# A change to a kernel

A Trainium2 kernel in raw Bass. Each change is traced through the code before it is run; then its result is given, and at the end why.

## The inputs

The reference program's inputs, by name, type and shape:

~~~text
x: float32 [8, 128, 128]
ctx_1024: float32 [8, 128, 128]
g_xattn: float32 [1]
g_ffn: float32 [1]
L0_xattn_Wq: float32 [128, 128]
L0_xattn_bq: float32 [128]
L0_xattn_Wk: float32 [128, 128]
L0_xattn_bk: float32 [128]
L0_xattn_Wv: float32 [128, 128]
L0_xattn_bv: float32 [128]
L0_xattn_Wo: float32 [128, 128]
L0_xattn_bo: float32 [128]
L0_ffn_gate_w: float32 [16, 128]
L0_ffn_gate_bias: float32 [16]
L0_ffn_w1: float32 [16, 96, 128]
L0_ffn_w2: float32 [16, 128, 96]
L0_ffn_w3: float32 [16, 96, 128]
L0_ffn_ws1: float32 [96, 128]
L0_ffn_ws2: float32 [128, 96]
L0_ffn_ws3: float32 [96, 128]
~~~

## The kernel

This version passes the check below. Parts that the changes do not touch are left out, as marked.

~~~python
from contextlib import ExitStack
import numpy as np
import concourse.bass as bass
from concourse import mybir
F32 = mybir.dt.float32
F32R = mybir.dt.float32r
BF16 = mybir.dt.bfloat16
ALU = mybir.AluOpType
ACT = mybir.ActivationFunctionType
AX_X = mybir.AxisListType.X
B, S, D = 8, 128, 128
H = 16
DK = D // H
NT = B * S
# ... lines 15 to 20 stand in the diff
TOP_G, TOP_E = 2, 4
SCALE = 2.5
EPS = 1e-5
PARTS = 3
SLOTS = {"q": (0, 0, 0, 1, 1, 2), "k": (0, 1, 2, 0, 1, 0)}
NS = len(SLOTS["q"])
KROWS = NS * DK
MROWS = KROWS + PARTS
NBLK = NE * NI // 128 + 1
SENT, MASKED, TAKEN = -3e38, -1e38, 3e38
def rows_of(k):
    return (NE * NI, NE * NI + NI) if k == 0 else ((k - 1) * 128, k * 128)
def flamingo(nc, x, k_pack, ctxT1, w_pack, vectors, w13T, w2T, out):
    with ExitStack() as stack:
        def sb(name, shape, dt=F32):
# ... lines 36 to 43 stand in the diff
        xb_sb = sb("xb_sb", [128, B, D])
        xn_sb = sb("xn_sb", [128, B, D])
# ... lines 46 to 52 stand in the diff
        gb_sb, gates = vec_sb[:, 2 * D:2 * D + NE], vec_sb[:, 2 * D + NE:2 * D + NE + 2]
        tg = sb("tg", [128, 2])
        w13_sb = sb("w13_sb", [128, 2, NE * NI + NI])
        w13hi = sb("w13hi", [128, 2, NE * NI + NI], F32R)
        w13lo = sb("w13lo", [128, 2, NE * NI + NI], F32R)
# ... lines 58 to 66 stand in the diff
        PT = sb("PT", [128, 2, H, S])
        negmax = sb("negmax", [128, 2, HP])
        maxrest = sb("maxrest", [128, 2, HP])
        maxpart = sb("maxpart", [128, 2, PARTS, HP], BF16)
        mT_sb = sb("mT_sb", [2 * PARTS * HP, 2, S], BF16)
        OA = sb("OA", [128, 4 * S])
        rden = sb("rden", [128, H])
        on_sb = sb("on_sb", [128, H, DK])
        onT = sb("onT", [128, S])
        stats = sb("stats", [128, B, 6])
        mv = sb("mv", [128, B, 2])
        lnv, rstd = sb("lnv", [128, B]), sb("rstd", [128, B])
        nt = sb("nt", [128, 3, B])
        x2T = sb("x2T", [128, HT])
        x2hi = [sb(f"x2hi{h}", [128, HT], F32R) for h in range(NHALF)]
        x2lo = [sb(f"x2lo{h}", [128, HT], F32R) for h in range(NHALF)]
        eneg = sb("eneg", [128, HB, NE])
        score = sb("score", [128, HB, NE])
# ... lines 85 to 90 left out
        masked = sb("masked", [128, HB, NE + TOP_E])
        top8 = sb("top8", [128, HB, 8])
        taken = sb("taken", [128, HB, NE + TOP_E])
        wsel = sb("wsel", [128, HB, NE])
        wsum = sb("wsum", [128, 3, HB])
        comb = sb("comb", [128, HB, NE])
        combrest = sb("combrest", [128, HB, NE])
        combpart = sb("combpart", [128, HB, PARTS, NE], BF16)
        combT = [sb(f"combT{h}", [PARTS * NE, HT], BF16) for h in range(NHALF)]
        sel = sb("sel", [PARTS * NE, NE, NI], BF16)
        hact = PT[:, 0, 0:12, :].rearrange("p (i c) q -> p i (c q)", i=3)
        silu = PT[:, 1, 0:8, :].rearrange("p (i c) q -> p i (c q)", i=2)
        su = PT[:, 1, 8:16, :].rearrange("p (i c) q -> p i (c q)", i=2)
# ... lines 104 to 111 stand in the diff
        ident_ready, bident_ready, consts = sem("ident_ready"), sem("bident_ready"), sem("consts")
        vpad_ready, kones = sem("vpad_ready"), sem("kones")
        xb_ready, sel_ready, wsplit = sem("xb_ready"), sem("sel_ready"), sem("wsplit")
        pool_step, dve_step = sem("pool_step"), sem("dve_step")
# ... lines 116 to 123 stand in the diff
        s1_done, max_read = sem("s1_done"), sem("max_read")
        parts_done, mt_done, mt_copied = sem("parts_done"), sem("mt_done"), sem("mt_copied")
        m_in = [sem("m_in0"), sem("m_in1")]
        s2_done, exp_done, pv_done, oa_ready = (sem("s2_done"), sem("exp_done"), sem("pv_done"),
                                                sem("oa_ready"))
        ot_done, on_ready, onT_done, onT_ready = (sem("ot_done"), sem("on_ready"), sem("onT_done"),
                                                  sem("onT_ready"))
        wo_done, x2_done = sem("wo_done"), sem("x2_done")
        x2T_ps, x2T_copied, x2hi_ready, x2lo_ready = (sem("x2T_ps"), sem("x2T_copied"),
                                                      sem("x2hi_ready"), sem("x2lo_ready"))
        logit_done, eneg_ready, comb_ready = sem("logit_done"), sem("eneg_ready"), sem("comb_ready")
        combT_ps, combT_ready = sem("combT_ps"), sem("combT_ready")
        g_done, u_done, c_done = sem("g_done"), sem("u_done"), sem("c_done")
        silu_done, u_read, h_done = sem("silu_done"), sem("u_read"), sem("h_done")
        hhi_done, hlo_done, hy_done = sem("hhi_done"), sem("hlo_done"), sem("hy_done")
# ... lines 139 to 150 stand in the diff
            return s - s // NBLK
        def wait_u_read(eng, s):
            if s >= 0 and s % NBLK:
# ... lines 154 to 185 stand in the diff
                for ph in range(2):
                    n = PARTS * HP
                    sp.dma_start(QS[h][64 * ph + KROWS:64 * ph + MROWS, :, ts],
                                 mT_sb[n * ph:n * ph + n, b % 2, :]).then_inc(m_in[b % 2], 16)
            for h in range(NHALF):
                sp.wait_ge(out_ready, h + 1)
                sp.dma_start(out[HB * h:HB * h + HB].rearrange("b s d -> s b d"),
                             o_sb[:, HB * h:HB * h + HB, :]).then_inc(out_sent, 16)
            sp.wait_ge(out_sent, 16 * NHALF)
        @block.gpsimd
        def _(pool):
            steps = [0]
            def step(ins):
                steps[0] += 1
                ins.then_inc(pool_step, 1)
                pool.wait_ge(pool_step, steps[0])
            step(pool.memset(identF[:, :], 0.0))
            pool.affine_select(out=identF[:, :], in_=identF[:, :], compare_op=ALU.not_equal, fill=1.0,
                               base=0, pattern=[[-1, 128]], channel_multiplier=1).then_inc(ident_ready, 1)
            pool.memset(KS[1][:, :, :].bitcast(F32), ONES2).then_inc(kones, 1)
            pool.wait_ge(ident_ready, 1)
            pool.tensor_copy(identB[:, :], identF[:, :]).then_inc(bident_ready, 1)
            step(pool.memset(v_pad[:, :, :, :], 0.0))
            pool.memset(v_pad[:, :, :, DK:DK + 1], 1.0).then_inc(vpad_ready, 1)
            pool.memset(masked[:, :, NE:NE + TOP_E], SENT).then_inc(consts, 1)
# ... lines 211 to 214 left out
            pool.wait_ge(vec_in, 16)
            pool.wait_ge(tanh_ready, 1)
            step(pool.tensor_scalar(bo_sb, bo_sb, tg[:, 0:1], None, ALU.mult))
            pool.wait_ge(x0_in, 16)
            pool.wait_ge(x1_in, 16)
            pool.tensor_tensor(xb_sb[:, :, :], x_sb[:, :, :],
# ... lines 221 to 227 stand in the diff
            step(pool.memset(sel[:, :, :], 0.0))
            for p in range(PARTS):
                ins = pool.affine_select(out=sel[:, :, :], in_=sel[:, :, :], compare_op=ALU.not_equal,
                                         fill=1.0, base=-NE * p, pattern=[[-1, NE], [0, NI]],
                                         channel_multiplier=1)
                if p < PARTS - 1:
                    step(ins)
                else:
                    ins.then_inc(sel_ready, 1)
            pool.wait_ge(w2_in, 32)
            pool.tensor_copy(w2hi[0:NI, 0, :], w2_sb[0:NI, 0, :])
            step(pool.tensor_copy(w2hi[:, 1:NBLK, :], w2_sb[:, 1:NBLK, :]))
            pool.tensor_tensor(w2lo[0:NI, 0, :], w2_sb[0:NI, 0, :], w2hi[0:NI, 0, :].bitcast(F32),
                               ALU.subtract)
            pool.tensor_tensor(w2lo[:, 1:NBLK, :], w2_sb[:, 1:NBLK, :],
                               w2hi[:, 1:NBLK, :].bitcast(F32), ALU.subtract).then_inc(wsplit, 1)
            def low_x2(h):
                pool.wait_ge(x2T_copied, h + 1)
                pool.wait_ge(x2hi_ready, h + 1)
                pool.tensor_tensor(x2lo[h][:, :], x2T[:, :], x2hi[h][:, :].bitcast(F32),
                                   ALU.subtract).then_inc(x2lo_ready, 1)
            low_x2(0)
            for s in range(2 * NBLK):
                r = rows_of(s % NBLK)
# ... lines 252 to 255 left out
                pool.tensor_tensor(hlo[0:n, s % 3, :], hact[0:n, s % 3, :],
                                   hhi[0:n, s % 3, :].bitcast(F32), ALU.subtract).then_inc(hlo_done, 1)
                if s == X2T_AT + 1:
                    low_x2(1)
        @block.scalar
        def _(act):
# ... lines 262 to 298 stand in the diff
            def move_maxima(b):
                act.wait_ge(mt_done, b + 1)
                if b >= 2:
                    act.wait_ge(m_in[b % 2], 32 * (b // 2))
                act.activation(mT_sb[:, b % 2, :], mT_ps, ACT.Copy).then_inc(mt_copied, 1)
            def exponentials(b, c):
                act.wait_ge(s2_done, 2 * b + c + 1)
                if b >= 2 and c == 0:
                    act.wait_ge(pv_done, b - 1)
                act.activation(PT[:, b % 2, :, :].rearrange("k (p h) q -> k p h q", p=2)
                               [:, :, 4 * c:4 * c + 4, :].rearrange("k p h q -> k p (h q)"),
                               ps[:, S2B:S2B + 2, :], ACT.Exp, scale=DK ** -0.5).then_inc(exp_done, 1)
            def move_values(b):
# ... lines 312 to 314 left out
                act.activation(OA[:, :], bank(OB), ACT.Copy).then_inc(oa_ready, 1)
            def move_onT(b):
                act.wait_ge(onT_done, b + 1)
                if b:
                    act.wait_ge(wo_done, b)
                act.activation(onT[:, :], bank(OB, S), ACT.Copy).then_inc(onT_ready, 1)
            def move_x2T(h):
                act.wait_ge(x2T_ps, h + 1)
                act.activation(x2hi[h][:, :], bank(MB), ACT.Copy).then_inc(x2hi_ready, 1)
# ... lines 324 to 326 left out
                act.activation(x2T[:, :], bank(MB), ACT.Copy).then_inc(x2T_copied, 1)
            def sigmoid_exp(h):
                act.wait_ge(logit_done, h + 1)
                act.activation(eneg[:, :, :], ps[:, MB, 0:HB * NE].rearrange("p (t e) -> p t e", e=NE),
                               ACT.Exp, scale=-1.0).then_inc(eneg_ready, 1)
            def move_combT(h):
                act.wait_ge(combT_ps, h + 1)
                act.activation(combT[h][:, :], combT_bank, ACT.Copy).then_inc(combT_ready, 1)
            for i in range(B + 3):
                if 1 <= i <= B:
# ... lines 337 to 354 stand in the diff
                n = r[1] - r[0]
                act.wait_ge(g_done, s + 1)
                wait_u_read(act, s - 2)
                act.activation(silu[0:n, s % 2, :], ps[0:n, GB + s % 2, :],
                               ACT.Silu).then_inc(silu_done, 1)
            def high_h(s):
                r = rows_of(s % NBLK)
# ... lines 362 to 365 left out
                act.activation(hhi[0:n, s % 3, :], hact[0:n, s % 3, :], ACT.Copy).then_inc(hhi_done, 1)
            def move_yT(h):
                act.wait_ge(hy_done, NBLK * (h + 1))
                if h:
                    act.wait_ge(y_ps, h)
                act.activation(yT[:, :], bank(YB), ACT.Copy).then_inc(yT_ready, 1)
            for s in range(2 * NBLK):
# ... lines 373 to 383 left out
                if s == NBLK + DOWN_LAG:
                    move_yT(0)
            high_h(2 * NBLK - 1)
            move_yT(1)
        @block.vector
        def _(dve):
            steps = [0]
            def step(ins):
                steps[0] += 1
                ins.then_inc(dve_step, 1)
                dve.wait_ge(dve_step, steps[0])
            dve.memset(KS[0][:, :, :].bitcast(F32), ONES2).then_inc(kones, 1)
            def ln_stats(src, b):
                return dve.bn_stats(stats[:, b, :], src[:, b, :])
            def ln_variance(cols):
                for b in range(cols.start, cols.stop):
# ... lines 400 to 439 stand in the diff
            def ln_all_stats(cols):
                for b in range(cols.start, cols.stop):
                    ins = ln_stats(x_sb, b)
# ... lines 443 to 467 stand in the diff
                if b:
                    dve.wait_ge(mt_done, b)
                step(dve.tensor_copy(maxpart[:, :, 0, :], negmax[:, :, :]))
                step(dve.tensor_tensor(maxrest[:, :, :], negmax[:, :, :], maxpart[:, :, 0, :],
                                       ALU.subtract))
                step(dve.tensor_copy(maxpart[:, :, 1, :], maxrest[:, :, :]))
                dve.tensor_tensor(maxpart[:, :, 2, :], maxrest[:, :, :], maxpart[:, :, 1, :],
                                  ALU.subtract).then_inc(parts_done, 1)
            def normalize(b):
                o = bank(TB).rearrange("q (h r) -> q h r", r=32)
# ... lines 478 to 480 left out
                step(dve.reciprocal(rden[:, :], o[:, :, DK]))
                if b:
                    dve.wait_ge(onT_done, b)
                dve.tensor_tensor(on_sb[:, :, :], o[:, :, 0:DK],
                                  rden[:, :].unsqueeze(2).broadcast_to([128, H, DK]),
                                  ALU.mult).then_inc(on_ready, 1)
            def residual(b):
# ... lines 488 to 494 stand in the diff
            def route_scores(h):
                dve.wait_ge(eneg_ready, h + 1)
                step(dve.tensor_scalar(eneg[:, :, :], eneg[:, :, :], 1.0, None, ALU.add))
                step(dve.reciprocal(score[:, :, :], eneg[:, :, :]))
                step(dve.tensor_tensor(biased[:, :, :], score[:, :, :],
                                       gb_sb.unsqueeze(1).broadcast_to([128, HB, NE]), ALU.add))
# ... lines 501 to 508 left out
                step(dve.tensor_tensor(gtop[:, 4, :], gtop[:, 0, :], gtop[:, 3, :], ALU.add))
            def route_groups():
                gs = gtop[:, 4, :].rearrange("p (t g) -> p t g", g=NG)
                other = gs.unsqueeze(2).broadcast_to([128, HB, NG, NG])
# ... lines 513 to 528 left out
            def route_top():
                for t in range(HB):
                    ins = dve.max(top8[:, t, :], masked[:, t, :])
                step(ins)
                step(dve.memset(top8[:, :, TOP_E:8], SENT))
                for t in range(HB):
                    ins = dve.match_replace(taken[:, t, :], top8[:, t, :], masked[:, t, :], TAKEN)
                step(ins)
            def route_weights(h):
                step(dve.scalar_tensor_tensor(wsel[:, :, :], taken[:, :, 0:NE], TAKEN / 2,
                                              score[:, :, :], ALU.is_ge, ALU.mult))
                step(dve.tensor_reduce(wsum[:, 0, :], wsel[:, :, :], AX_X, ALU.add))
                step(dve.tensor_scalar(wsum[:, 1, :], wsum[:, 0, :], 1e-20, None, ALU.add))
                step(dve.reciprocal(wsum[:, 2, :], wsum[:, 1, :]))
                step(dve.scalar_tensor_tensor(comb[:, :, :], wsel[:, :, :], SCALE,
                                              wsum[:, 2, :].unsqueeze(2).broadcast_to([128, HB, NE]),
# ... lines 545 to 547 left out
                step(dve.tensor_copy(combpart[:, :, 0, :], comb[:, :, :]))
                step(dve.tensor_tensor(combrest[:, :, :], comb[:, :, :], combpart[:, :, 0, :],
                                       ALU.subtract))
# ... lines 551 to 572 stand in the diff
                    route_groups()
                if i == HB + 5:
# ... lines 575 to 581 stand in the diff
                n = r[1] - r[0]
                dve.wait_ge(silu_done, s + 1)
                dve.wait_ge(u_done, s + 1)
# ... lines 585 to 587 left out
                if k == 0:
                    dve.tensor_tensor(hact[0:n, s % 3, :], silu[0:n, s % 2, :], ps[0:n, UB + s % 2, :],
                                      ALU.mult).then_inc(h_done, 1)
                else:
                    if s >= 2:
                        dve.wait_ge(h_done, s - 1)
                    dve.tensor_tensor(su[:, s % 2, :], silu[:, s % 2, :], ps[:, UB + s % 2, :],
# ... lines 595 to 597 left out
                    dve.tensor_tensor(hact[:, s % 3, :], su[:, s % 2, :], ps[:, CB + s % 2, :],
                                      ALU.mult).then_inc(h_done, 1)
            def finish(h):
                dve.wait_ge(y_ps, h + 1)
                dve.scalar_tensor_tensor(o_sb[:, HB * h:HB * h + HB, :].rearrange("p b d -> p (b d)"),
                                         bank(MB), tg[:, 1:2],
                                         x2_sb[:, HB * h:HB * h + HB, :].rearrange("p b d -> p (b d)"),
                                         ALU.mult, ALU.add).then_inc(out_ready, 1)
            for s in range(2 * NBLK):
# ... lines 607 to 615 left out
                if s == NBLK + DOWN_LAG + 1:
                    finish(0)
            finish(1)
        @block.tensor
        def _(pe):
# ... lines 621 to 673 stand in the diff
                    pe.wait_ge(exp_done, n)
                for i in range(4):
                    for ph in range(2):
                        hp = 4 * c + i
                        rows = slice(64 * ph, 64 * ph + MROWS)
                        ins = matmul(ps[:, S2B + ph, i * S:(i + 1) * S], KS[h][rows, hp, ts],
                                     QS[h][rows, hp, ts])
                ins.then_inc(s2_done, 1)
            def transpose_maxima(b):
# ... lines 683 to 689 stand in the diff
                    pe.wait_ge(on_ready, b - 2)
                pe.transpose(mT_ps, maxpart[:, :, :, :].rearrange("q p r h -> q (p r h)"),
                             identB[:, :]).then_inc(mt_done, 1)
            def values(b):
                pe.wait_ge(exp_done, 2 * b + 2)
# ... lines 695 to 701 stand in the diff
                        ins = matmul(ps[32 * j:32 * j + 32, OB, g * S:(g + 1) * S],
                                     v_pad[:, b, head, :], PT[:, b % 2, head, :])
                ins.then_inc(pv_done, 1)
            def transpose_values(b):
                pe.wait_ge(oa_ready, b + 1)
                pe.wait_ge(mt_copied, min(b + 3, B))
                if b:
                    pe.wait_ge(on_ready, b)
                for g in range(4):
                    ins = pe.transpose(ps[:, TB, g * S:(g + 1) * S], OA[:, g * S:(g + 1) * S],
                                       identF[:, :])
                ins.then_inc(ot_done, 1)
            def transpose_normalized(b):
                pe.wait_ge(on_ready, b + 1)
                pe.transpose(bank(OB, S), on_sb[:, :, :].rearrange("q h d -> q (h d)"),
# ... lines 717 to 725 stand in the diff
                for b in range(HB * h, HB * h + HB):
                    pe.wait_ge(xn_ready, B + b + 1)
                    ins = pe.transpose(ps[:, MB, (b % HB) * S:(b % HB + 1) * S], xn_sb[:, b, :],
                                       identF[:, :])
                ins.then_inc(x2T_ps, 1)
            def logits(h):
                pe.wait_ge(x2T_copied, h + 1)
                pe.wait_ge(x2hi_ready, h + 1)
                for t in range(HB):
                    ins = matmul(ps[:, MB, t * NE:(t + 1) * NE], x2T[:, t * S:(t + 1) * S], gw_sb)
                ins.then_inc(logit_done, 1)
            def transpose_comb(h):
                pe.wait_ge(comb_ready, h + 1)
                for t in range(HB):
# ... lines 740 to 768 stand in the diff
                return matmul(o, wlo, hi, start=False, stop=stop)
            def up(s):
                h, k = divmod(s, NBLK)
                r = rows_of(k)
                n = r[1] - r[0]
                cols = slice(*r)
# ... lines 775 to 780 left out
                split_product(ps[0:n, GB + s % 2, :], w13hi[:, 0, cols], w13lo[:, 0, cols],
                              x2hi[h][:, :], x2lo[h][:, :]).then_inc(g_done, 1)
                wait_u_read(pe, s - 2)
                split_product(ps[0:n, UB + s % 2, :], w13hi[:, 1, cols], w13lo[:, 1, cols],
# ... lines 785 to 796 left out
            def down(s):
# ... lines 798 to 806 left out
                split_product(bank(YB), w2hi[0:n, k, :], w2lo[0:n, k, :], hhi[0:n, s % 3, :],
                              hlo[0:n, s % 3, :], start=(k == 0), stop=(k == NBLK - 1)).then_inc(hy_done, 1)
            def transpose_y(h):
# ... lines 810 to 812 left out
                for t in range(HB):
                    ins = pe.transpose(ps[:, MB, t * D:(t + 1) * D], yT[:, t * S:(t + 1) * S],
                                       identF[:, :])
                ins.then_inc(y_ps, 1)
            for s in range(2 * NBLK + DOWN_LAG):
                if s < 2 * NBLK:
# ... lines 819 to 825 left out
                if s == COMBT_AT:
                    transpose_comb(1)
                if s == NBLK + DOWN_LAG + 1:
# ... lines 829 to 834 stand in the diff
           L0_xattn_Wv, L0_xattn_bv, L0_xattn_Wo, L0_xattn_bo, L0_ffn_gate_w, L0_ffn_gate_bias,
           L0_ffn_w1, L0_ffn_w2, L0_ffn_w3, L0_ffn_ws1, L0_ffn_ws2, L0_ffn_ws3):
    import concourse.bacc as bacc
    from concourse.bass_utils import run_bass_kernel_spmd
    def column(a):
        return np.asarray(a).reshape(D, 1)
    def side_by_side(*arrays):
        return np.ascontiguousarray(np.concatenate([np.asarray(a) for a in arrays], -1))
    def features_first(w, shared):
        return np.concatenate([np.asarray(w).reshape(NE * NI, D), np.asarray(shared)], 0).T
    ctxT = np.asarray(ctx_1024).reshape(NT, D).T
    w2 = np.transpose(np.asarray(L0_ffn_w2), (0, 2, 1)).reshape(NE * NI, D)
    w1, w3 = features_first(L0_ffn_w1, L0_ffn_ws1), features_first(L0_ffn_w3, L0_ffn_ws3)
# ... lines 848 to 855 stand in the diff
        "w13T": np.ascontiguousarray(np.stack([w1, w3], 1)),
        "w2T": np.ascontiguousarray(np.concatenate([w2, np.asarray(L0_ffn_ws2).T], 0)),
    }
    nc = bacc.Bacc("TRN2", target_bir_lowering=False, num_devices=1)
    args = [nc.dram_tensor(f"in_{n}", a.shape, mybir.dt.from_np(a.dtype), kind="ExternalInput").ap()
            for n, a in arrays.items()]
    out = nc.dram_tensor("out", (B, S, D), F32, kind="ExternalOutput").ap()
# ... lines 863 to 865 left out
~~~

## The check

Each version is built for the chip and then run in the instruction-level simulator with its race detector on. The run must end, and the outputs must be finite and agree with the reference within bounds. A version can fail by a data race, a semaphore race, a deadlock, NaN or inf, wrong values, a read of memory that it has not written, or a refusal by the build. The simulator fills memory that was never written with NaN and refuses most reads of bytes that still belong to an earlier tile.

## Change 1, to the kernel above

~~~diff
--- before.py
+++ after.py
@@ -15,6 +15,9 @@
 NHALF = 2
 HB = B // NHALF
 HT = NT // NHALF
+QT = NT // 4
+NQ = NT // QT
+QB = QT // S
 HP = H // 2
 NE, NI, NG = 16, 96, 4
 EG = NE // NG
@@ -36,8 +39,8 @@
             return stack.enter_context(nc.sbuf_tensor(name, shape, dt))
         def sem(name):
             return stack.enter_context(nc.semaphore(name))
-        k_sb = sb("k_sb", [128, D + 2 + HT])
-        ctx1_sb = sb("ctx1_sb", [128, HT])
+        k_sb = sb("k_sb", [128, D + 2 + QT])
+        ctx1_sb = sb("ctx1_sb", [128, NT - QT])
         w_sb = sb("w_sb", [128, 3 * D + NE])
         vec_sb = sb("vec_sb", [128, 2 * D + NE + 2])
         x_sb = sb("x_sb", [128, B, D])
@@ -46,7 +49,6 @@
         xnT = sb("xnT", [128, NT])
         x2_sb = sb("x2_sb", [128, B, D])
         wk_sb, bk_sb, bq_sb = k_sb[:, 0:D], k_sb[:, D:D + 1], k_sb[:, D + 1:D + 2]
-        ctx_sb = [k_sb[:, D + 2:D + 2 + HT], ctx1_sb[:, :]]
         wq_sb, wv_sb, wo_sb = w_sb[:, 0:D], w_sb[:, D:2 * D], w_sb[:, 2 * D:3 * D]
         gw_sb = w_sb[:, 3 * D:3 * D + NE]
         bv_sb, bo_sb = vec_sb[:, 0:D], vec_sb[:, D:2 * D]
@@ -58,9 +60,8 @@
         w2_sb = sb("w2_sb", [128, NBLK, D])
         w2hi, w2lo = sb("w2hi", [128, NBLK, D], F32R), sb("w2lo", [128, NBLK, D], F32R)
         identF, identB = sb("identF", [128, 128]), sb("identB", [128, 128], BF16)
-        full = sb("full", [128, HT])
-        rest = sb("rest", [128, HT])
-        part = {"q": sb("qpart", [128, NS, HT], BF16), "k": sb("kpart", [128, NS, HT], BF16)}
+        rest = sb("rest", [128, 2, QT])
+        part = {"q": sb("qpart", [128, 2, NS, QT], BF16), "k": sb("kpart", [128, 2, NS, QT], BF16)}
         QS = [sb(f"QS{h}", [128, HP, HT], BF16) for h in range(NHALF)]
         KS = [sb(f"KS{h}", [128, HP, HT], BF16) for h in range(NHALF)]
         v_pad = sb("v_pad", [128, B, H, 32])
@@ -104,8 +105,8 @@
         hhi, hlo = sb("hhi", [128, 3, HT], F32R), sb("hlo", [128, 3, HT], F32R)
         yT = sb("yT", [128, HT])
         o_sb = xb_sb
-        scr = {t: [nc.dram_tensor(f"scr_{t}{h}", [H * DK, NS * HT], BF16, kind="Internal").ap()
-                   for h in range(NHALF)] for t in "qk"}
+        scr = {t: [nc.dram_tensor(f"scr_{t}{c}", [H * DK, NS * QT], BF16, kind="Internal").ap()
+                   for c in range(NQ)] for t in "qk"}
         ps = stack.enter_context(nc.psum_tensor("ps", [128, 8, 512], F32))
         x0_in, x1_in, kp_in, ctx1_in = sem("x0_in"), sem("x1_in"), sem("kp_in"), sem("ctx1_in")
         w_in, vec_in, w13_in, w2_in = sem("w_in"), sem("vec_in"), sem("w13_in"), sem("w2_in")
@@ -116,8 +117,8 @@
         tanh_ready = sem("tanh_ready")
         kproj, qproj, vproj = sem("kproj"), sem("qproj"), sem("vproj")
         proj_moved, slots_ready = sem("proj_moved"), sem("slots_ready")
-        scr_out = {t: [sem(f"scr_out_{t}{h}") for h in range(NHALF)] for t in "qk"}
-        stacked = {t: [sem(f"stacked_{t}{h}") for h in range(NHALF)] for t in "qk"}
+        scr_out = {t: [sem(f"scr_out_{t}{c}") for c in range(NQ)] for t in "qk"}
+        stacked = {t: [sem(f"stacked_{t}{c}") for c in range(NQ)] for t in "qk"}
         var_ready, rstd_guess = sem("var_ready"), sem("rstd_guess")
         xn_ready, xnT_ps, xnT_ready = sem("xn_ready"), sem("xnT_ps"), sem("xnT_ready")
         v_ready = sem("v_ready")
@@ -139,12 +140,16 @@
         yT_ready, y_ps, out_ready, out_sent = (sem("yT_ready"), sem("y_ps"), sem("out_ready"),
                                                sem("out_sent"))
         block = stack.enter_context(nc.Block())
-        S1B, S2B, OB, TB, YB, MB = 0, 2, 4, 5, 6, 7
+        S1B, S2B, OB, TB, YB, MB = (0, 6), 2, 4, 5, 6, 7
         GB, UB, CB = 0, 2, 4
         mT_ps = ps[0:2 * PARTS * HP, TB, 0:S // 2].bitcast(BF16)
         combT_bank = ps[0:PARTS * NE, MB, 0:HT // 2].bitcast(BF16)
         def bank(n, cols=512):
             return ps[:, n, 0:cols]
+        def ctxT(first, n):
+            if first < QT:
+                return k_sb[:, D + 2 + first:D + 2 + first + n]
+            return ctx1_sb[:, first - QT:first - QT + n]
         def tok(b):
             return b // HB, slice((b % HB) * S, (b % HB + 1) * S)
         def routed(s):
@@ -154,32 +159,44 @@
                 eng.wait_ge(u_read, routed(s))
             elif s >= 0:
                 eng.wait_ge(h_done, s + 1)
-        PROJ = [("k", 0), ("q", 0), ("k", 1), ("q", 1)]
+        PROJ = [(t, c) for c in range(NQ) for t in "kq"]
+        PROJ_BANK = {("k", 0): 0, ("q", 0): 1, ("k", 1): 4, ("q", 1): 5, ("k", 2): 3, ("q", 2): 4}
+        def proj_ps(t, c):
+            cols = slice(QT * (c == 3), QT * (c == 3) + QT)
+            return ps[:, PROJ_BANK[t, min(c, 2)], cols]
+        def gather(eng, n):
+            t, c = PROJ[n]
+            dst = QS if t == "q" else KS
+            cols = slice(QT * (c % 2), QT * (c % 2) + QT)
+            eng.wait_ge(scr_out[t][c], 16)
+            if t == "k":
+                eng.wait_ge(kones, 2)
+            for ph in range(2):
+                src = scr[t][c][HP * DK * ph:HP * DK * (ph + 1), :]
+                eng.dma_start(dst[c // 2][64 * ph:64 * ph + KROWS, :, cols],
+                              src.rearrange("(h d) (s t) -> (d s) h t", d=DK, s=NS)
+                              ).then_inc(stacked[t][c], 16)
         @block.sync
         def _(sp):
-            sp.dma_start(x_sb[:, 0:HB, :], x[0:HB].rearrange("b s d -> s b d")).then_inc(x0_in, 16)
+            sp.dma_start(x_sb[:, 0:QB, :], x[0:QB].rearrange("b s d -> s b d")).then_inc(x0_in, 16)
             sp.dma_start(k_sb[:, :], k_pack).then_inc(kp_in, 16)
-            sp.dma_start(x_sb[:, HB:B, :], x[HB:B].rearrange("b s d -> s b d")).then_inc(x1_in, 16)
+            sp.dma_start(x_sb[:, QB:B, :], x[QB:B].rearrange("b s d -> s b d")).then_inc(x1_in, 16)
             sp.dma_start(ctx1_sb[:, :], ctxT1).then_inc(ctx1_in, 16)
             def spread(n):
-                t, h = PROJ[n]
+                t, c = PROJ[n]
                 sp.wait_ge(slots_ready, n + 1)
-                sp.dma_start(scr[t][h], part[t][:, :, :].rearrange("p s t -> p (s t)"))\
-                    .then_inc(scr_out[t][h], 16)
-            def gather(n):
-                t, h = PROJ[n]
-                dst = QS if t == "q" else KS
-                sp.wait_ge(scr_out[t][h], 16)
-                if t == "k":
-                    sp.wait_ge(kones, 2)
-                for ph in range(2):
-                    src = scr[t][h][HP * DK * ph:HP * DK * (ph + 1), :]
-                    sp.dma_start(dst[h][64 * ph:64 * ph + KROWS, :, :],
-                                 src.rearrange("(h d) (s t) -> (d s) h t", d=DK, s=NS)
-                                 ).then_inc(stacked[t][h], 16)
-            for n in range(len(PROJ)):
+                sp.dma_start(scr[t][c], part[t][:, c % 2, :, :].rearrange("p s t -> p (s t)"))\
+                    .then_inc(scr_out[t][c], 16)
+            spread(0)
+            spread(1)
+            gather(sp, 0)
+            spread(2)
+            gather(sp, 1)
+            spread(3)
+            gather(sp, 2)
+            gather(sp, 3)
+            for n in range(4, len(PROJ)):
                 spread(n)
-                gather(n)
             for b in range(B):
                 h, ts = tok(b)
                 sp.wait_ge(mt_copied, b + 1)
@@ -221,7 +238,7 @@
                                bo_sb.unsqueeze(1).broadcast_to([128, B, D]),
                                ALU.add).then_inc(xb_ready, 1)
             for i in range(2):
-                pool.wait_ge(w13_in, 16)
+                pool.wait_ge(w13_in, 16 * (i + 1))
                 step(pool.tensor_copy(w13hi[:, i, :], w13_sb[:, i, :]))
                 pool.tensor_tensor(w13lo[:, i, :], w13_sb[:, i, :], w13hi[:, i, :].bitcast(F32),
                                    ALU.subtract).then_inc(wsplit, 1)
@@ -262,37 +279,37 @@
             act.dma_start(w_sb[:, :], w_pack).then_inc(w_in, 16)
             act.dma_start(vec_sb[:, :], vectors.partition_broadcast(128)).then_inc(vec_in, 16)
             act.preload_act_table_set("natural_log_exp_and_others")
-            def move_projection(n, bias, proj_done, count, bank_no):
-                t, h = PROJ[n]
-                act.wait_ge(proj_done, count)
-                if n:
-                    act.wait_ge(slots_ready, n)
-                act.activation(full[:, :], bank(bank_no), ACT.Identity, bias=bias)
-                if n >= 2:
-                    act.wait_ge(scr_out[t][0], 16)
-                act.activation(part[t][:, 0, :], bank(bank_no), ACT.Identity,
-                               bias=bias).then_inc(proj_moved, 1)
+            def first_part(n):
+                t, c = PROJ[n]
+                act.wait_ge(kproj if t == "k" else qproj, min(c, 2) + 1)
+                if c >= 2:
+                    act.wait_ge(scr_out[t][c - 2], 16)
+                act.activation(part[t][:, c % 2, 0, :], proj_ps(t, c), ACT.Identity,
+                               bias=bk_sb if t == "k" else bq_sb).then_inc(proj_moved, 1)
             def guess_rstd(n, cols):
                 act.wait_ge(var_ready, n + 1)
                 act.activation(lnv[:, cols], nt[:, 0, cols], ACT.Ln).then_inc(rstd_guess, 1)
                 act.wait_ge(rstd_guess, 2 * n + 1)
                 act.activation(rstd[:, cols], lnv[:, cols], ACT.Exp, scale=-0.5).then_inc(rstd_guess, 1)
-            def move_xnT(h):
-                act.wait_ge(xnT_ps, h + 1)
-                act.activation(xnT[:, HT * h:HT * h + HT], bank(2 + h), ACT.Copy).then_inc(xnT_ready, 1)
-            guess_rstd(0, slice(0, HB))
+            def move_xnT(n):
+                cols = XN_COLS[n]
+                act.wait_ge(xnT_ps, n + 1)
+                act.activation(xnT[:, cols], bank(2 + n % 2, cols.stop - cols.start),
+                               ACT.Copy).then_inc(xnT_ready, 1)
+            guess_rstd(0, slice(0, QB))
+            act.dma_start(w13_sb[:, 0, :], w13T[:, 0, :]).then_inc(w13_in, 16)
             act.wait_ge(kp_in, 16)
-            move_projection(0, bk_sb, kproj, 1, 0)
             move_xnT(0)
-            guess_rstd(1, slice(HB, B))
-            move_projection(1, bq_sb, qproj, 1, 4)
+            first_part(0)
+            guess_rstd(1, slice(QB, B))
+            first_part(1)
+            first_part(2)
             move_xnT(1)
-            move_projection(2, bk_sb, kproj, 2, 1)
-            move_projection(3, bq_sb, qproj, 2, 5)
-            act.dma_start(w13_sb[:, :, :], w13T).then_inc(w13_in, 16)
-            act.dma_start(w2_sb[:, 1:NBLK, :],
-                          w2T[0:NE * NI, :].rearrange("(k p) n -> p k n", p=128)).then_inc(w2_in, 16)
-            act.dma_start(w2_sb[0:NI, 0, :], w2T[NE * NI:NE * NI + NI, :]).then_inc(w2_in, 16)
+            first_part(3)
+            move_xnT(2)
+            for n in range(4, len(PROJ)):
+                first_part(n)
+            act.dma_start(w13_sb[:, 1, :], w13T[:, 1, :]).then_inc(w13_in, 16)
             act.wait_ge(vec_in, 16)
             act.activation(tg[:, :], gates, ACT.Tanh).then_inc(tanh_ready, 1)
             act.preload_act_table_set("natural_log_exp_and_others")
@@ -337,18 +354,24 @@
                     move_maxima(i - 1)
                 if i == HB + 3:
                     guess_rstd(2, slice(0, HB))
+                if 2 <= i < B + 2:
+                    exponentials(i - 2, 0)
                 if i >= 3:
                     move_values(i - 3)
                 if i == HB + 4:
                     move_x2T(0)
                 if 2 <= i < B + 2:
-                    exponentials(i - 2, 0)
+                    exponentials(i - 2, 1)
                 if i >= 3:
                     move_onT(i - 3)
-                if 2 <= i < B + 2:
-                    exponentials(i - 2, 1)
                 if i == HB + 4:
                     sigmoid_exp(0)
+                if i == 2:
+                    for n in range(4, len(PROJ)):
+                        gather(act, n)
+                    act.dma_start(w2_sb[:, 1:NBLK, :], w2T[0:NE * NI, :]
+                                  .rearrange("(k p) n -> p k n", p=128)).then_inc(w2_in, 16)
+                    act.dma_start(w2_sb[0:NI, 0, :], w2T[NE * NI:NE * NI + NI, :]).then_inc(w2_in, 16)
             guess_rstd(3, slice(HB, B))
             def silus(s):
                 r = rows_of(s % NBLK)
@@ -400,40 +423,41 @@
                     ins = dve.bn_aggr(mv[:, b, :], stats[:, b, :])
                 step(ins)
                 dve.tensor_scalar(nt[:, 0, cols], mv[:, cols, 1], EPS, None, ALU.add).then_inc(var_ready, 1)
-            def ln_apply(n, src, cols):
+            def ln_refine(n, cols):
                 dve.wait_ge(rstd_guess, 2 * n + 2)
                 step(dve.tensor_tensor(nt[:, 1, cols], rstd[:, cols], rstd[:, cols], ALU.mult))
                 step(dve.scalar_tensor_tensor(nt[:, 2, cols], nt[:, 1, cols], -0.5, nt[:, 0, cols],
                                               ALU.mult, ALU.mult))
                 step(dve.scalar_tensor_tensor(nt[:, 1, cols], nt[:, 2, cols], 1.5, rstd[:, cols],
                                               ALU.add, ALU.mult))
+            def ln_apply(src, cols):
                 for b in range(cols.start, cols.stop):
                     dve.tensor_scalar(xn_sb[:, b, :], src[:, b, :], mv[:, b, 0:1], nt[:, 1, b:b + 1],
                                       ALU.subtract, ALU.mult).then_inc(xn_ready, 1)
             def split(n):
-                t, h = PROJ[n]
-                p = part[t]
+                t, c = PROJ[n]
+                p, left = part[t][:, c % 2, :, :], rest[:, n % 2, :]
                 dve.wait_ge(proj_moved, n + 1)
-                if n:
-                    dve.wait_ge(slots_ready, n)
+                if n >= 2:
+                    dve.wait_ge(slots_ready, n - 1)
+                step(dve.scalar_tensor_tensor(left, proj_ps(t, c), bk_sb if t == "k" else bq_sb,
+                                              p[:, 0, :], ALU.add, ALU.subtract))
                 if t == "q":
-                    step(dve.tensor_tensor(rest[:, :], full[:, :], p[:, 0, :], ALU.subtract))
-                    dve.tensor_copy(p[:, 1:3, :], p[:, 0:1, :].broadcast_to([128, 2, HT]))
-                    step(dve.tensor_copy(p[:, 3, :], rest[:, :]))
+                    step(dve.tensor_copy(p[:, 3, :], left))
+                    dve.tensor_copy(p[:, 1:3, :], p[:, 0:1, :].broadcast_to([128, 2, QT]))
                     dve.tensor_copy(p[:, 4, :], p[:, 3, :])
-                    last = dve.tensor_tensor(p[:, 5, :], rest[:, :], p[:, 3, :], ALU.subtract)
+                    last = dve.tensor_tensor(p[:, 5, :], left, p[:, 3, :], ALU.subtract)
                 else:
-                    step(dve.tensor_tensor(rest[:, :], full[:, :], p[:, 0, :], ALU.subtract))
-                    step(dve.tensor_copy(p[:, 1, :], rest[:, :]))
+                    step(dve.tensor_copy(p[:, 1, :], left))
                     dve.tensor_copy(p[:, 3:5, :], p[:, 0:2, :])
                     dve.tensor_copy(p[:, 5, :], p[:, 0, :])
-                    last = dve.tensor_tensor(p[:, 2, :], rest[:, :], p[:, 1, :], ALU.subtract)
+                    last = dve.tensor_tensor(p[:, 2, :], left, p[:, 1, :], ALU.subtract)
                 last.then_inc(slots_ready, 1)
             def move_v(n):
                 dve.wait_ge(vproj, n + 1)
                 dve.tensor_tensor(
                     v_pad[:, HB * n:HB * n + HB, :, 0:DK],
-                    bank(6 + n).rearrange("p (b h d) -> p b h d", b=HB, d=DK),
+                    bank(OB).rearrange("p (b h d) -> p b h d", b=HB, d=DK),
                     bv_sb.rearrange("p (h d) -> p h d", d=DK).unsqueeze(1)
                     .broadcast_to([128, HB, H, DK]), ALU.add).then_inc(v_ready, 1)
             lo4, hi4 = slice(0, HB), slice(HB, B)
@@ -443,25 +467,26 @@
                 step(ins)
                 ln_variance(cols)
             dve.wait_ge(x0_in, 16)
-            ln_all_stats(lo4)
+            ln_all_stats(slice(0, QB))
+            ln_refine(0, slice(0, QB))
+            ln_apply(x_sb, slice(0, QB))
             dve.wait_ge(x1_in, 16)
-            ln_all_stats(hi4)
-            ln_apply(0, x_sb, lo4)
+            ln_all_stats(slice(QB, B))
+            dve.wait_ge(kp_in, 16)
             split(0)
-            ln_apply(1, x_sb, hi4)
+            ln_refine(1, slice(QB, B))
+            ln_apply(x_sb, slice(QB, 2 * QB))
             split(1)
             split(2)
-            dve.wait_ge(vec_in, 16)
-            dve.wait_ge(vpad_ready, 1)
-            move_v(0)
-            split(3)
-            move_v(1)
+            ln_apply(x_sb, slice(2 * QB, B))
+            for n in range(3, len(PROJ)):
+                split(n)
             def maxima(b, c):
                 dve.wait_ge(s1_done, 2 * b + c + 1)
                 if b and c == 0:
                     dve.wait_ge(parts_done, b)
                 dve.tensor_reduce(negmax[:, :, 4 * c:4 * c + 4],
-                                  ps[:, S1B:S1B + 2, :].rearrange("q p (h k) -> q p h k", k=S),
+                                  ps[:, S1B[c]:S1B[c] + 2, :].rearrange("q p (h k) -> q p h k", k=S),
                                   AX_X, ALU.max, negate=True).then_inc(max_read, 1)
             def maxima_parts(b):
                 dve.wait_ge(max_read, 2 * b + 2)
@@ -488,7 +513,7 @@
                 dve.wait_ge(wo_done, b + 1)
                 if b == 0:
                     dve.wait_ge(xb_ready, 1)
-                dve.scalar_tensor_tensor(x2_sb[:, b, :], bank(YB, D), tg[:, 0:1], xb_sb[:, b, :],
+                dve.scalar_tensor_tensor(x2_sb[:, b, :], ps[:, OB, S:S + D], tg[:, 0:1], xb_sb[:, b, :],
                                          ALU.mult, ALU.add).then_inc(x2_done, 1)
                 dve.wait_ge(x2_done, b + 1)
                 step(ln_stats(x2_sb, b))
@@ -551,22 +576,28 @@
                 step(dve.tensor_copy(combpart[:, :, 1, :], combrest[:, :, :]))
                 dve.tensor_tensor(combpart[:, :, 2, :], combrest[:, :, :], combpart[:, :, 1, :],
                                   ALU.subtract).then_inc(comb_ready, 1)
-            for i in range(B + 3):
+            for i in range(B + 4):
                 if i < B:
                     maxima(i, 0)
+                if i == 0:
+                    dve.wait_ge(vec_in, 16)
+                    dve.wait_ge(vpad_ready, 1)
+                if i < 2:
+                    move_v(i)
+                if i >= 4:
+                    residual(i - 4)
+                if i == HB + 3:
+                    ln_variance(lo4)
                 if i < B:
                     maxima(i, 1)
-                if i >= 3:
+                if i == HB + 3:
+                    ln_refine(2, lo4)
+                    dve.wait_ge(xnT_ps, len(XN_COLS))
+                    ln_apply(x2_sb, lo4)
+                if 3 <= i < B + 3:
                     normalize(i - 3)
                 if i < B:
                     maxima_parts(i)
-                if i >= 3:
-                    residual(i - 3)
-                if i == HB + 2:
-                    ln_variance(lo4)
-                if i == HB + 3:
-                    dve.wait_ge(xnT_ps, NHALF)
-                    ln_apply(2, x2_sb, lo4)
                 if i == HB + 4:
                     dve.wait_ge(consts, 2)
                     route_scores(0)
@@ -575,7 +606,8 @@
                     route_top()
                     route_weights(0)
             ln_variance(hi4)
-            ln_apply(3, x2_sb, hi4)
+            ln_refine(3, hi4)
+            ln_apply(x2_sb, hi4)
             def ffn_step(s):
                 k = s % NBLK
                 r = rows_of(k)
@@ -621,53 +653,67 @@
             def matmul(o, lhsT, rhs, start=True, stop=True):
                 return pe.matmul(o, lhsT, rhs, start=start, stop=stop)
             def project_v(n):
+                if n:
+                    pe.wait_ge(v_ready, n)
+                else:
+                    pe.wait_ge(slots_ready, len(PROJ))
                 for b in range(HB * n, HB * n + HB):
-                    ins = matmul(ps[:, 6 + n, (b % HB) * D:(b % HB + 1) * D],
-                                 ctx_sb[n][:, (b % HB) * S:(b % HB + 1) * S], wv_sb)
+                    ins = matmul(ps[:, OB, (b % HB) * D:(b % HB + 1) * D], ctxT(b * S, S), wv_sb)
                 ins.then_inc(vproj, 1)
-            def transpose_xn(h):
-                for b in range(HB * h, HB * h + HB):
+            def transpose_xn(n):
+                cols = XN_COLS[n]
+                if n == 2:
+                    pe.wait_ge(xnT_ready, 1)
+                for b in range(cols.start // S, cols.stop // S):
                     pe.wait_ge(xn_ready, b + 1)
-                    ins = pe.transpose(ps[:, 2 + h, (b % HB) * S:(b % HB + 1) * S], xn_sb[:, b, :],
-                                       identF[:, :])
+                    at = b * S - cols.start
+                    ins = pe.transpose(ps[:, 2 + n % 2, at:at + S], xn_sb[:, b, :], identF[:, :])
                 ins.then_inc(xnT_ps, 1)
-            def project_q(h):
-                pe.wait_ge(xnT_ready, h + 1)
-                matmul(bank(4 + h), wq_sb, xnT[:, HT * h:HT * h + HT]).then_inc(qproj, 1)
+            def project_k(n):
+                cols = XN_COLS[n]
+                if n == 1:
+                    pe.wait_ge(ctx1_in, 16)
+                if n == 2:
+                    pe.wait_ge(xnT_ready, 2)
+                matmul(bank(PROJ_BANK["k", n], cols.stop - cols.start), wk_sb,
+                       ctxT(cols.start, cols.stop - cols.start)).then_inc(kproj, 1)
+            def project_q(n):
+                cols = XN_COLS[n]
+                pe.wait_ge(xnT_ready, n + 1)
+                if n == 2:
+                    pe.wait_ge(slots_ready, 3)
+                matmul(bank(PROJ_BANK["q", n], cols.stop - cols.start), wq_sb,
+                       xnT[:, cols]).then_inc(qproj, 1)
             pe.wait_ge(kp_in, 16)
-            matmul(bank(0), wk_sb, ctx_sb[0]).then_inc(kproj, 1)
+            project_k(0)
             pe.wait_ge(ident_ready, 1)
             pe.wait_ge(w_in, 16)
             transpose_xn(0)
             project_q(0)
-            pe.wait_ge(ctx1_in, 16)
-            matmul(bank(1), wk_sb, ctx_sb[1]).then_inc(kproj, 1)
+            project_k(1)
             transpose_xn(1)
             project_q(1)
-            project_v(0)
-            project_v(1)
+            transpose_xn(2)
+            project_k(2)
+            project_q(2)
             def scores(b, c):
                 n = 2 * b + c
                 h, ts = tok(b)
-                if n == 0:
-                    pe.wait_ge(proj_moved, 3)
-                if n == 0 or n == 2 * HB:
-                    pe.wait_ge(stacked["k"][h], 32)
-                    pe.wait_ge(stacked["q"][h], 32)
-                if n:
-                    pe.wait_ge(max_read, n)
+                if c == 0 and b % QB == 0:
+                    pe.wait_ge(stacked["k"][b // QB], 32)
+                    pe.wait_ge(stacked["q"][b // QB], 32)
+                if n >= 2:
+                    pe.wait_ge(max_read, n - 1)
                 for i in range(4):
                     for ph in range(2):
                         hp = 4 * c + i
                         rows = slice(64 * ph, 64 * ph + KROWS)
-                        ins = matmul(ps[:, S1B + ph, i * S:(i + 1) * S], QS[h][rows, hp, ts],
+                        ins = matmul(ps[:, S1B[c] + ph, i * S:(i + 1) * S], QS[h][rows, hp, ts],
                                      KS[h][rows, hp, ts])
                 ins.then_inc(s1_done, 1)
             def scores_less_max(b, c):
                 n = 2 * b + c
                 h, ts = tok(b)
-                if n == 0:
-                    pe.wait_ge(xnT_ready, 2)
                 if c == 0:
                     pe.wait_ge(m_in[b % 2], 32 * (b // 2 + 1))
                 if n:
@@ -683,7 +729,6 @@
                 pe.wait_ge(parts_done, b + 1)
                 if b == 0:
                     pe.wait_ge(bident_ready, 1)
-                    pe.wait_ge(proj_moved, 4)
                 else:
                     pe.wait_ge(mt_copied, b)
                 if b >= 3:
@@ -695,7 +740,7 @@
                 if b == 0:
                     pe.wait_ge(v_ready, 2)
                 else:
-                    pe.wait_ge(onT_ready, b)
+                    pe.wait_ge(x2_done, b)
                 for g in range(4):
                     for j in range(4):
                         head = 4 * g + j
@@ -717,9 +762,7 @@
                              identF[:, :]).then_inc(onT_done, 1)
             def project_out(b):
                 pe.wait_ge(onT_ready, b + 1)
-                if b:
-                    pe.wait_ge(x2_done, b)
-                matmul(bank(YB, D), onT[:, :], wo_sb).then_inc(wo_done, 1)
+                matmul(ps[:, OB, S:S + D], onT[:, :], wo_sb).then_inc(wo_done, 1)
             def transpose_x2(h):
                 if h:
                     pe.wait_ge(combT_ready, h)
@@ -740,29 +783,31 @@
                     ins = pe.transpose(combT_bank[:, t * S:(t + 1) * S],
                                        combpart[:, t, :, :].rearrange("p r e -> p (r e)"), identB[:, :])
                 ins.then_inc(combT_ps, 1)
-            for i in range(B + 3):
+            for i in range(B + 4):
                 if i < B:
                     scores(i, 0)
+                if i < 2:
+                    project_v(i)
+                if i >= 4:
+                    project_out(i - 4)
                 if 1 <= i <= B:
                     transpose_maxima(i - 1)
-                if i >= 3:
+                if 2 <= i < B + 2:
+                    scores_less_max(i - 2, 0)
+                if 3 <= i < B + 3:
                     values(i - 3)
                 if i < B:
                     scores(i, 1)
                 if i == HB + 4:
                     transpose_x2(0)
-                if i >= 3:
+                if 3 <= i < B + 3:
                     transpose_values(i - 3)
                 if 2 <= i < B + 2:
-                    scores_less_max(i - 2, 0)
-                if i >= 3:
+                    scores_less_max(i - 2, 1)
+                if 3 <= i < B + 3:
                     transpose_normalized(i - 3)
                 if i == HB + 4:
                     logits(0)
-                if 2 <= i < B + 2:
-                    scores_less_max(i - 2, 1)
-                if i >= 3:
-                    project_out(i - 3)
             def split_product(o, whi, wlo, hi, lo, start=True, stop=True):
                 matmul(o, whi, hi, start=start, stop=False)
                 matmul(o, whi, lo, start=False, stop=False)
@@ -829,6 +874,7 @@
                     transpose_y(0)
             transpose_y(1)
 ONES2 = float(np.array([0x3F803F80], np.uint32).view(np.float32)[0])
+XN_COLS = (slice(0, QT), slice(QT, 2 * QT), slice(2 * QT, NT))
 DOWN_LAG = 3
 X2T_AT, LOGITS_AT, COMBT_AT = 0, 2, 7
 def kernel(x, ctx_1024, g_xattn, g_ffn, L0_xattn_Wq, L0_xattn_bq, L0_xattn_Wk, L0_xattn_bk,
@@ -848,8 +894,8 @@
     arrays = {
         "x": np.ascontiguousarray(x),
         "k_pack": side_by_side(np.asarray(L0_xattn_Wk).T, column(L0_xattn_bk), column(L0_xattn_bq),
-                               ctxT[:, 0:HT]),
-        "ctxT1": side_by_side(ctxT[:, HT:NT]),
+                               ctxT[:, 0:QT]),
+        "ctxT1": side_by_side(ctxT[:, QT:NT]),
         "w_pack": side_by_side(np.asarray(L0_xattn_Wq).T, np.asarray(L0_xattn_Wv).T,
                                np.asarray(L0_xattn_Wo).T, np.asarray(L0_ffn_gate_w).T),
         "vectors": side_by_side(L0_xattn_bv, L0_xattn_bo, L0_ffn_gate_bias, g_xattn, g_ffn),
~~~

### Trace

1. Hunks in order.
- Constants: QT=256, NQ=4, QB=2.
- SBUF: `k_sb` holds 256 context columns and `ctx1_sb` 768. `full` goes. `rest` and `part` gain a two-slot dimension.
- Scratch tensors, `scr_out` and `stacked` become one per quarter.
- PSUM: S1B becomes (0, 6). `ctxT`, `PROJ_BANK` and `proj_ps` are new, and `gather` moves out of the sync block and takes the engine.
- sync: x is split at QB, and spreads and gathers interleave. gpsimd: the wait on `w13_in` becomes `16 * (i + 1)`.
- scalar: `first_part` replaces `move_projection`. The w13 load becomes two DMAs. Gathers 4..7 and w2 move to i == 2. Exponentials are reordered.
- vector: `ln_refine` is separated, `split` reads PSUM, V goes through bank 4, and `residual` reads bank 4 columns S:S+D one trip later.
- tensor: new projections, double-buffered scores, `project_out` one trip later, several waits removed. Host packing is cut at QT.

2. Context indices: `ctxT(0, 256)` reads `k_sb` columns D+2 to D+258, the end of a row of D+2+256. `ctxT(256, 256)` reads `ctx1_sb[0:256]`, and `ctxT(512, 512)` reads `[256:768]` of 768. The host packs `ctxT[:, QT:NT]`, 768 columns. All inside, and `pe.wait_ge(ctx1_in, 16)` at n == 1 precedes both uses.

3. Projection banks: k0→0, q0→1, k1→4, q1→5, k2 and k3→3, q2 and q3→4. Does q2 overwrite k1 in bank 4? `project_q(2)` waits `slots_ready` 3, which `split(2)` (k1) raises after waiting `proj_moved` 3, so both readers are done. Does k2 overwrite the transposes in bank 3? `project_k(2)` waits `xnT_ready` 2. Does `transpose_xn(2)` overwrite bank 2? It waits `xnT_ready` 1. These are covered.

4. Removed waits: `scores(0, 0)` writes banks 0 and 1 without `proj_moved` 3, but it waits stacked k0 and q0, behind `slots_ready` 1 and 2. `scores_less_max(0, 0)` lost `xnT_ready` 2. The tensor queue itself waited `xnT_ready` 3 in `project_q(2)`, and bank 3's readers precede `parts_done` 1, hence `m_in`. `transpose_maxima(0)` lost `proj_moved` 4; `parts_done` 1 follows every split. `project_v(0)` waits `slots_ready` 8 before bank 4.

5. Prologue deadlock? Vector: stats of 0..1, `ln_refine(0)` waits `rstd_guess` 2 from scalar's first call. Scalar then moves xnT 0 (`xn_ready` 2), and runs `first_part(0)` and `guess_rstd(1)`, which needs `var_ready` 2. That comes before `split(0)`. `ln_refine(1)` takes `rstd_guess` 4. `split(1)` and `split(2)` take `proj_moved` 2 and 3, both issued before `move_xnT(1)`. `first_part(4)` waits `scr_out` k0 from `spread(0)`, and `first_part(6)` waits k1 from `spread(2)`. sync reaches both without needing a later split. No cycle.

6. `part` reuse: c=2 writes slot 0, held by c=0. The wait `act.wait_ge(scr_out[t][c - 2], 16)` covers the spread's read, and vector writes follow `proj_moved`. `rest` slot n % 2 is guarded by `slots_ready` n-1.

7. Score banks: n=2 (b=1, c=0) reuses banks 0 and 1 and waits `max_read` 1, the maxima of n=0. n=15 waits 14, covering n=13. `transpose_x2(0)` at i=8 writes bank 7 after `transpose_maxima(7)`, which waits `parts_done` 8; `maxima_parts(7)` waited `max_read` 16. Closed.

8. Bank 4 in the middle: at i=6, tensor runs `project_out(2)` after `onT_ready` 3, then `values(3)` after `x2_done` 3, which `residual(2)` raises on vector at i=6 before `maxima(6, 1)`. Tensor reaches `scores(6, 1)` afterwards, so no circular need. Last trips: vector i=7 does `residual(3)`, `ln_variance(lo4)` and `maxima(7, 1)`, then waits `rstd_guess` 6 from scalar i=7. i=11 does `project_out(7)` and `residual(7)`. Bank 5 keeps `on_ready` b-2 and `mt_copied` min(b+3, 8).

9. Could two engines read one bank together? `split(4)` reads bank 3 columns 0:256 after `proj_moved` 5. Scalar's `first_part(6)` reads bank 3 columns 256:512 after `kproj` 3 and `scr_out` k1, neither of which follows `split(4)`. The Trainium skill's page on PSUM counts reads by two engines of one bank and quadrant as a collision even on disjoint columns. This pair, and bank 4 with `split(5)` and `first_part(7)`, is unordered. Whether the simulator's detector counts read against read is not shown, so it stays open as a possible fault.

10. `w13_in`: scalar issues `act.dma_start(w13_sb[:, 0, :], w13T[:, 0, :]).then_inc(w13_in, 16)` after `guess_rstd(0)`, and the second half with the same semaphore after `first_part(7)`. Does anything on scalar wait for the first to complete before the second is issued? The waits between are `kp_in`, `xnT_ps`, `kproj`, `qproj`, `var_ready`, `rstd_guess` and `scr_out`; none is `w13_in`.

11. The waiter: gpsimd runs `pool.wait_ge(tanh_ready, 1)` first, and the tanh is issued after the second w13 DMA. So at `wait_ge(w13_in, 16)` for i=0 both DMAs have been issued. A value of 16 may be the first DMA's sixteen, the second's sixteen, or a mixture.

12. Might the shared scalar queue order them? The Trainium skill's DMA page says completion is not FIFO per issuing engine, and that two in-flight DMAs sharing a semaphore can fill each other's count. So `pool.tensor_copy(w13hi[:, 0, :], w13_sb[:, 0, :])` may start before half 0 has landed. Only the wait for 32 at i=1 is unambiguous. The old code had one DMA and the count 16. Elsewhere partial counts are avoided: `w2_in` is awaited at 32, `stacked` at 32, and `m_in` is paced by scalar's `m_in` wait. This finding does not close.

13. Remaining places: `scalar_tensor_tensor` in `split` takes one PSUM input, a [128, 1] SBUF scalar and a bf16 SBUF tensor, which is legal, with `kp_in` awaited first. `ln_apply(x2_sb, lo4)` waits `xnT_ps` 3 before overwriting `xn_sb`. Gathers 4..7 on scalar at i=2 precede `scores(4, 0)`.

14. Weighing: the shared `w13_in` with an intermediate wait is present on every schedule as an ordering gap, and a detector of semaphore races should report it. The read-read bank overlap (data race) ranks second, since it depends on the detector's treatment. Deadlock and wrong values look unlikely. The forecast is a semaphore race on `w13_in`.

Verdict before the run: it fails with a semaphore race (chance of passing: 17 in 100).

### Result

The version failed with a data race.

~~~text
PsumBankConflict: PSUM bank conflict (core 0): Activation READ(ps) and the earlier DVE READ(ps) both use PSUM bank 3, partitions 0-31, and nothing orders them: the earlier instruction is DVE instruction #54 and engine Activation is only synchronized with DVE instructions through #48.
Prior Instruction I-680 : DVE TensorScalarPtr wait:S[slots_ready]>=3 out=[dt.float32@rest_set:[[512, 128], [1, 256]]] in=[dt.float32@ps_set+1536:[[4096, 128], [1, 256]], dt.float32@k_sb_set+128:[[386, 128], [1, 1]], dt.bfloat16@kpart_set:[[3072, 128], [1, 256]]] op0=AluOpType.add reverse0=False op1=AluOpType.subtract reverse1=False apply_transpose=False is_tensor_scalar_addr=False is_scalar_tensor_tensor=True is_tensor_tensor_scan=False negate_second_output=False  update:S[dve_step]++1
Current Instruction I-284 : ACT Activation wait:S[scr_out_k1]>=16 out=[dt.bfloat16@kpart_set+1536:[[3072, 128], [1, 256]]] in=[dt.float32@ps_set+1792:[[4096, 128], [1, 256]], dt.float32@k_sb_set+128:[[386, 128], [1, 1]], 1, 0] func=ActivationFunctionType.Identity  update:S[proj_moved]++1
~~~

## Trying a fix

Step 9 found this. Bank 3's earlier reader, DVE #54 (I-680, `slots_ready` 3, `ps_set+1536`), is `split(4)`; Activation I-284 (`scr_out_k1`, `ps_set+1792`) is `first_part(6)`, synchronized only through #48. Order it, and `first_part(7)` behind `split(5)`. Step 10's `w13_in` gap needs 32.

~~~diff
--- before.py
+++ after.py
@@ -239,5 +239,5 @@
                                ALU.add).then_inc(xb_ready, 1)
             for i in range(2):
-                pool.wait_ge(w13_in, 16 * (i + 1))
+                pool.wait_ge(w13_in, 32)
                 step(pool.tensor_copy(w13hi[:, i, :], w13_sb[:, i, :]))
                 pool.tensor_tensor(w13lo[:, i, :], w13_sb[:, i, :], w13hi[:, i, :].bitcast(F32),
@@ -285,4 +285,6 @@
                 if c >= 2:
                     act.wait_ge(scr_out[t][c - 2], 16)
+                if c == 3:
+                    act.wait_ge(slots_ready, n - 1)
                 act.activation(part[t][:, c % 2, 0, :], proj_ps(t, c), ACT.Identity,
                                bias=bk_sb if t == "k" else bq_sb).then_inc(proj_moved, 1)
~~~

For n = 6 and 7 the new waits are `slots_ready` 5 and 6, raised at the end of `split(4)` and `split(5)`. Those need only `proj_moved` 5 and 6, which scalar issued earlier, so no cycle forms. The count 32 covers both w13 DMAs, and both are issued before `tanh_ready`. Banks 4 to 7 in the main loop look ordered. The remaining risk is a fault in a left-out line that the early stop hid. Chance of passing: 82 in 100.

The patched version passed the check.

The run bears out the bank conflict, and the patch cures it. The `w13_in` hunk was not tested alone and nothing ran on a chip. It gives up splitting half 0 before half 1 lands; a semaphore per half at `w13_in` would keep that. The forecast's "Those need only `proj_moved` 5 and 6" is false: `split(4)` and `split(5)` also wait `slots_ready` 3 and 4. Still no cycle forms.

## Why change 1 failed

The rule is the one that step 9 takes from the Trainium skill's PSUM page: ScalarE and VectorE reads of one bank and quadrant at once collide, even on disjoint columns, with error 1004 and wrong data. On a chip the fault shows when the two reads overlap in time. The original kernel gave each projection a bank of its own, and its `split` read `full` in SBUF.

The trace in hindsight. Step 9 found the exact pair and the twin in bank 4, then went wrong in leaving it open: "Whether the simulator's detector counts read against read is not shown". The PSUM page that the step cites counts reads against reads, so the pair was a fault to forecast.

Step 14 then ranked it second, as dependent on the detector. It did not compare the two places on the scalar queue. `first_part(6)` stands in the loop before `act.dma_start(w13_sb[:, 1, :], w13T[:, 1, :])`, the DMA that makes `w13_in` ambiguous, so the bank conflict is met earlier there.

Steps 10 to 12 on `w13_in` hold: the second DMA's increments are ordered neither after gpsimd's wait for 16 nor after the first DMA's increments. Whether the checker would report it is not shown: the failing run ended with the bank conflict, and the patched version waits for 32 in both trips.

Step 3 asked only whether writes overran readers in these banks; that part stands.

To carry over. When a change packs two results into one PSUM bank and lets the scalar and vector engines each read them, check that waits order every access of one engine to that bank and quadrant against every access of the other, disjoint columns and read against read included.
